# A change to a kernel

A Trainium2 kernel in raw Bass. Each change is traced through the code before it is run; then its result is given, and at the end why.

## The inputs

From the reference program:

~~~python
kernel_name = 'mk_xattn_seq_d1_seqx_r4_33b51e'
~~~

The reference program's inputs, by name, type and shape:

~~~text
x: float32 [8, 512, 512]
ctx_2048: float32 [8, 1601, 512]
L0_xattn_ln1_w: float32 [512]
L0_xattn_ln1_b: float32 [512]
L0_xattn_ln2_w: float32 [512]
L0_xattn_ln2_b: float32 [512]
L0_xattn_maa_x: float32 [512]
L0_xattn_maa_w: float32 [512]
L0_xattn_maa_k: float32 [512]
L0_xattn_maa_v: float32 [512]
L0_xattn_maa_r: float32 [512]
L0_xattn_maa_g: float32 [512]
L0_xattn_maa_w1: float32 [512, 160]
L0_xattn_maa_w2: float32 [5, 32, 512]
L0_xattn_time_decay: float32 [512]
L0_xattn_decay_w1: float32 [512, 64]
L0_xattn_decay_w2: float32 [64, 512]
L0_xattn_faaaa: float32 [32, 16, 1]
L0_xattn_Wr: float32 [512, 512]
L0_xattn_Wk: float32 [512, 512]
L0_xattn_Wv: float32 [512, 512]
L0_xattn_Wg: float32 [512, 512]
L0_xattn_Wo: float32 [512, 512]
L0_xattn_gn_w: float32 [512]
L0_xattn_gn_b: float32 [512]
L0_xattn_fmaa_k: float32 [512]
L0_xattn_fmaa_r: float32 [512]
L0_xattn_fWk: float32 [512, 512]
L0_xattn_fWr: float32 [512, 512]
L0_xattn_fWv: float32 [512, 512]
~~~

## The kernel

This version passes the check below. Parts that the changes do not touch are left out, as marked.

~~~python
from contextlib import ExitStack
import numpy as np
import concourse.bass as bass
from concourse import mybir
F32 = mybir.dt.float32
BF16 = mybir.dt.bfloat16
ALU = mybir.AluOpType
ACT = mybir.ActivationFunctionType
P = 128
BATCH, T, C = 8, 512, 512
HEAD = 16
EPS = 1e-5
G = C // P
TILES = T // P
HG = P // HEAD
J4 = 4
SLOTS = HEAD // 2
LORA = 32
DECAY = 64
KINDS = ("w", "k", "v", "r", "g")
# ... lines 21 to 35 stand in the diff
        self.read = [None, None]
    def take(self, read_sem=None, value=None, per_row=None):
        at = self.n % 2
        self.n += 1
        free, self.read[at] = self.read[at], (read_sem, value, per_row)
# ... lines 41 to 52 left out
def wait(eng, sem, value):
    if isinstance(value, int) and value <= 0:
        return
    eng.wait_ge(sem, value)
def rows_done(b, ahead):
    return min(b + ahead + 1, BATCH) if isinstance(b, int) else b + ahead + 1
def build(nc, dram, out):
    with ExitStack() as ctx:
        def sb(name, shape, dt=F32):
            return ctx.enter_context(nc.sbuf_tensor(name, shape, dt))
# ... lines 63 to 66 left out
        W = {n: sb(f"W_{n}", [P, G, C]) for n in BIG}
        small = {n: sb(f"c_{n}", dram[n].shape, dram[n].dtype) for n in SMALL}
        vecs = small["vecs"]
# ... lines 70 to 72 left out
        def vec(name, c):
            return vecs[:, VECS.index(name), c:c + 1]
        bufA = sb("bufA", [P, TILES, C])
        bufB = sb("bufB", [P, G, T + 1])
        bufD = sb("bufD", [P, G, T])
        x1 = sb("x1", [P, TILES, C])
        mixed = {k: sb(f"mixed_{k}", [P, G, T]) for k in "kvrg"}
# ... lines 80 to 87 stand in the diff
        act_tmp = sb("act_tmp", [P, T])
# ... lines 89 to 95 stand in the diff
        yg = sb("yg", [P, G, T])
        ps_bc = [psum("ps_bc0"), psum("ps_bc1")]
# ... lines 98 to 100 left out
        big_in = {n: sem(f"{n}_in") for n in BIG}
        small_in, x_in, res_in, out_stored = sem("small_in"), sem("x_in"), sem("res_in"), sem("out_stored")
        stack_in = [sem("stack_in0"), sem("stack_in1")]
        consts_set = sem("consts_set")
        a_full, d_full = sem("a_full"), sem("d_full")
        bc_full, kv_set, s0_set, scan_set, rs_set, red_done = map(
            sem, ("bc_full", "kv_set", "s0_set", "scan_set", "rs_set", "red_done"))
        k_set, r_set, v_set, e_set, w_set, gp_set, th_set, gate_set = map(
            sem, ("k_set", "r_set", "v_set", "e_set", "w_set", "gp_set", "th_set", "gate_set"))
        vhi_set, vrest_set, vmid_set, vlo_set = map(sem, ("vhi_set", "vrest_set", "vmid_set", "vlo_set"))
        diag_set, diag_full, dv_set, y_set, cen_full, yc_set, sq_set, var_full = map(
            sem, ("diag_set", "diag_full", "dv_set", "y_set", "cen_full", "yc_set", "sq_set", "var_full"))
        gsd_set, grs_set, yn_set, z_set, yg_set = map(sem, ("gsd_set", "grs_set", "yn_set", "z_set", "yg_set"))
        ln_stats, ln_aggr, ln_sd, ln_rs, ln_norm, ln_out, ln_edge = (
            {n: sem(f"ln{n}_{name}") for n in (1, 2)}
            for name in ("stats", "aggr", "sd", "rs", "norm", "out", "edge"))
        sx_set, xxx_set, t_set, mul_set, mix_set, td_set = map(
            sem, ("sx_set", "xxx_set", "t_set", "mul_set", "mix_set", "td_set"))
        x1_set, sxc_set, xk_set, xr_set, rth_set, rr_set, relu_set, kk_set, rk_set, sum_set = map(
            sem, ("x1_set", "sxc_set", "xk_set", "xr_set", "rth_set", "rr_set", "relu_set", "kk_set", "rk_set",
                  "sum_set"))
        x_rows = dram["x"].rearrange("b (n p) c -> b p n c", p=P)
        out_rows = out.rearrange("b (n p) c -> b p n c", p=P)
        def stack_loaded(b, g):
            return STACK * (2 * b + g // 2 + 1)
        block = ctx.enter_context(nc.Block())
# ... lines 127 to 172 left out
        def _(pe):
# ... lines 174 to 179 left out
            def product(dst, lhs, rhs):
                for c in range(G):
                    last = nc.tensor.matmul(dst, lhs(c), rhs(c), start=(c == 0), stop=(c == G - 1))
                return last
            def transposes(n, b):
                pe.wait_ge(ln_norm[n], TILES * (b + 1))
                for c in range(G):
                    dst = bank_of(a_banks, ln_out[n], G * b + c + 1, G)
                    for t in range(TILES):
                        last = nc.tensor.transpose(dst[:, P * t:P * t + P], bufA[:, t, P * c:P * c + P],
                                                   small["ident"][:])
                    last.then_inc(a_full, 1)
            def low_rank(b):
                pe.wait_ge(xxx_set, G * (b + 1))
# ... lines 194 to 208 stand in the diff
            def decay(b):
                pe.wait_ge(mix_set, MULS * b + G)
                for h in range(2):
                    dst = bank_of(a_banks, td_set, 2 * b + h + 1, 2)
                    product(dst[0:DECAY, 0:T // 2], lambda c: small["dec1"][:, c, :],
                            lambda c: bufA[:, c, T // 2 * h:T // 2 * (h + 1)]).then_inc(a_full, 1)
            def project(b, g, kind):
                s = G * b + g
                cols = slice(P * g, P * g + P)
                read_sem = {"v": vhi_set, "k": k_set, "w": e_set, "r": r_set, "g": th_set}[kind]
# ... lines 219 to 225 stand in the diff
                    last = product(dst[:, :], lambda c: w[:, c, cols], lambda c: mixed[kind][:, c, :])
                last.then_inc(a_full, 1)
            def broadcast(b, g, j):
                wait(pe, kv_set, (G * b + g) * HEAD + j - 1)
                nc.tensor.matmul(ps_bc[j % 2][:, :], small["sel_v"][:, j % J4, :],
                                 v_stack[:, g % 2, j // J4, :], start=True, stop=True).then_inc(bc_full, 1)
            def reduce(b, g, i):
                s = G * b + g
                pe.wait_ge(rs_set, SLOTS * s + i + 1)
                if i == 0:
                    wait(pe, y_set, s)
                for e in range(2):
# ... lines 238 to 244 stand in the diff
                wait(pe, gsd_set, s)
                nc.tensor.matmul(ps_f[:, :], small["ones"][:], diag[:, :], start=True, stop=True).then_inc(diag_full, 1)
            def centre(s):
                pe.wait_ge(y_set, s + 1)
                nc.tensor.matmul(ps_f[:, :], small["center"][:], fin_y[:, :], start=True, stop=True).then_inc(cen_full, 1)
            def variance(s):
                pe.wait_ge(sq_set, s + 1)
                nc.tensor.matmul(ps_f[:, :], small["avg"][:], fin_s[:, :], start=True, stop=True).then_inc(var_full, 1)
            def out_proj(b, t):
                dst = bank_of(d_banks, x1_set, TILES * b + t + 1, TILES)
                pe.wait_ge(yg_set, G * (b + 1))
                product(dst[:, :], lambda c: yg[:, c, P * t:P * t + P], lambda c: W["Wo"][:, c, :]).then_inc(d_full, 1)
            def receptance(b, t):
                dst = bank_of(a_banks, rth_set, TILES * b + t + 1, TILES)
                pe.wait_ge(xr_set, G * (b + 1))
                product(dst[:, :], lambda c: bufD[:, c, P * t:P * t + P], lambda c: W["fWr"][:, c, :]).then_inc(a_full, 1)
            def key(b, f):
                dst = bank_of(a_banks, relu_set, G * b + f + 1, G)
                pe.wait_ge(xk_set, G * (b + 1))
                product(dst[:, :], lambda c: W["fWk"][:, c, P * f:P * f + P], lambda c: bufA[:, c, :]).then_inc(a_full, 1)
            def value(b, t):
                dst = bank_of(d_banks, rk_set, TILES * b + t + 1, TILES)
# ... lines 267 to 333 stand in the diff
            with pe.Fori(1, BATCH - 1) as b:
                a_banks.enter(b)
# ... lines 336 to 354 left out
        def _(act):
            banks = Banks(ps_a, ACT_JOBS)
            def job():
                src, number, _ = banks.take()
                act.wait_ge(a_full, number)
                return src
            def norm_sd(n, b):
                act.wait_ge(ln_aggr[n], TILES * (b + 1))
                nc.scalar.activation(sd[n][:, :], mv[n][:, :, 1], ACT.Sqrt, bias=eps[:, :]).then_inc(ln_sd[n], 1)
            def norm_out(n, b):
# ... lines 365 to 369 left out
                for c in range(G):
                    src = job()
                    nc.scalar.activation(bufB[:, c, 1:T + 1], src[:, :], ACT.Identity, bias=vec(f"ln{n}_b", c),
                                         scale=vec(f"ln{n}_w", c)).then_inc(ln_out[n], 1)
# ... lines 374 to 384 stand in the diff
                src = job()
                if kind == "v":
                    wait(act, dv_set, s - 1)
                    nc.scalar.activation(pv[:, par, :], src[:, :], ACT.Copy).then_inc(v_set, 1)
# ... lines 389 to 396 left out
                elif kind == "k":
                    wait(act, kv_set, HEAD * (s - 1))
                    wait(act, diag_set, s - 1)
                    nc.scalar.activation(pk[:, par, :], src[:, :], ACT.Copy).then_inc(k_set, 1)
                elif kind == "r":
                    wait(act, rs_set, SLOTS * (s - 1))
# ... lines 403 to 417 stand in the diff
                nc.scalar.activation(v_mid[:, :], v_rest[:, :], ACT.Copy).then_inc(vmid_set, 1)
            def centred(s):
                act.wait_ge(cen_full, s + 1)
                nc.scalar.activation(fin_y[:, :], ps_f[:, :], ACT.Copy).then_inc(yc_set, 1)
                wait(act, yn_set, s)
                nc.scalar.activation(fin_s[:, :], ps_f[:, :], ACT.Square).then_inc(sq_set, 1)
            def group_sd(s):
                act.wait_ge(var_full, s + 1)
                nc.scalar.activation(fin_s[:, :], ps_f[:, :], ACT.Sqrt, bias=eps[:, :]).then_inc(gsd_set, 1)
            def group_affine(s, g):
                act.wait_ge(yn_set, s + 1)
                nc.scalar.activation(fin_y[:, :], fin_y[:, :], ACT.Identity, bias=half_gn[:, 1, g:g + 1],
                                     scale=half_gn[:, 0, g:g + 1]).then_inc(z_set, 1)
            def receptance(b, t):
                nc.scalar.activation(bufB[:, t, 0:T], job()[:, :], ACT.Tanh, scale=0.5).then_inc(rth_set, 1)
                act.wait_ge(rth_set, TILES * b + t + 1)
                nc.scalar.activation(bufB[:, t, 0:T], bufB[:, t, 0:T], ACT.Identity, bias=half[:, :],
                                     scale=0.5).then_inc(rr_set, 1)
            def key(b, f):
# ... lines 437 to 490 stand in the diff
                row(b, True, True)
            banks.leave()
            last = BATCH - 1
            row(last, True, False)
# ... lines 495 to 504 left out
        def _(dve):
            banks = Banks(ps_d, DVE_JOBS)
            def job():
                src, number, _ = banks.take()
# ... lines 509 to 518 stand in the diff
                    nc.vector.tensor_tensor(two[:, e, 1:T + 1], ps_bc[e][:, :], pk[:, par, :], ALU.mult)\
                        .then_inc(kv_set, 1)
                if i == 0:
                    dve.wait_ge(w_set, s + 1)
# ... lines 523 to 538 left out
            def sum_y(s):
                dve.wait_ge(red_done, SLOTS * (s + 1))
                dve.wait_ge(dv_set, s + 1)
                wait(dve, yg_set, s)
                nc.vector.tensor_tensor(fin_y[:, :], ps_y[:, :], diag[:, :], ALU.add).then_inc(y_set, 1)
            def group_rs(s):
                dve.wait_ge(gsd_set, s + 1)
                nc.vector.reciprocal(fin_s[:, :], fin_s[:, :]).then_inc(grs_set, 1)
            def gate_silu(b, g):
                dve.wait_ge(th_set, G * b + g + 1)
                nc.vector.scalar_tensor_tensor(gate[:, g % 2, :], act_tmp[:, :], 1.0, gate[:, g % 2, :],
                                               ALU.add, ALU.mult).then_inc(gate_set, 1)
            def norm_stats(n, src, b, t):
                nc.vector.bn_stats(stats[n][:, t, :], src[:, t, :]).then_inc(ln_stats[n], 1)
            def norm_aggr(n, b):
                dve.wait_ge(ln_stats[n], TILES * (b + 1))
                nc.vector.memset(wait_carrier[:, :], 0.0)
                for t in range(TILES):
                    nc.vector.bn_aggr(mv[n][:, t, :], stats[n][:, t, :]).then_inc(ln_aggr[n], 1)
            def norm(n, src, b):
# ... lines 559 to 562 left out
                    dve.wait_ge(td_set, 2 * rows_done(b, 1))
                for t in range(TILES):
                    nc.vector.tensor_scalar(bufA[:, t, :], src[:, t, :], mv[n][:, t, 0:1], sd[n][:, t:t + 1],
                                            ALU.subtract, ALU.mult).then_inc(ln_norm[n], 1)
            def low_rank_in(b):
                wait(dve, th_set, G * b)
                for c in range(G):
                    dve.wait_ge(sx_set, G * b + c + 1)
                    nc.vector.scalar_tensor_tensor(xxx[:, c, :], bufD[:, c, :], vec("maa_x", c), bufB[:, c, 1:T + 1],
                                                   ALU.mult, ALU.add).then_inc(xxx_set, 1)
            def mixes(b, kind):
                if kind == "w":
                    dve.wait_ge(ln_out[1], G * (b + 1))
# ... lines 576 to 583 left out
            def residual(b, t):
                if t == 0:
                    dve.wait_ge(res_in, 16 * (b + 1))
                src = job()
# ... lines 588 to 602 stand in the diff
            def value(b, t):
                dve.wait_ge(rr_set, TILES * b + t + 1)
# ... lines 605 to 651 stand in the diff
            n = VECS.index("gn_w")
            nc.vector.tensor_scalar(half_gn[:, :, :], vecs[:, n:n + 2, :], 0.5, None, ALU.mult).then_inc(consts_set, 1)
            dve.wait_ge(x_in, 16)
            for t in range(TILES):
                norm_stats(1, bufA, 0, t)
# ... lines 657 to 665 stand in the diff
                row(b, True, True)
            banks.leave()
            last = BATCH - 1
            row(last, True, False)
# ... lines 670 to 680 left out
        def _(pool):
            def read_out(b, g, i):
                s = G * b + g
# ... lines 684 to 697 stand in the diff
                pool.wait_ge(grs_set, s + 1)
                nc.gpsimd.tensor_tensor(fin_y[:, :], fin_y[:, :], fin_s[:, :], ALU.mult).then_inc(yn_set, 1)
            def gated_y(b, g):
                s = G * b + g
                pool.wait_ge(z_set, s + 1)
                pool.wait_ge(gate_set, s + 1)
                if g == 0:
                    wait(pool, x1_set, TILES * b)
                nc.gpsimd.tensor_tensor(yg[:, g, :], fin_y[:, :], gate[:, g % 2, :], ALU.mult).then_inc(yg_set, 1)
            def edge(n, b):
                if n == 1:
                    wait(pool, mix_set, MULS * b)
                    wait(pool, sum_set, TILES * (b - 1))
                else:
                    pool.wait_ge(mix_set, MULS * rows_done(b, 1))
                nc.gpsimd.tensor_copy(bufB[:, :, 0], small["states"][:, b, n - 1, :]).then_inc(ln_edge[n], 1)
            def shift(n, b, done):
# ... lines 715 to 720 left out
                for c in range(G):
                    pool.wait_ge(ln_out[n], G * b + c + 1)
                    nc.gpsimd.tensor_tensor(bufD[:, c, :], bufB[:, c, 0:T], bufB[:, c, 1:T + 1], ALU.subtract)\
                        .then_inc(done, 1)
            def mixes(b, kind):
                for c in range(G):
# ... lines 727 to 774 stand in the diff
            last = BATCH - 1
            row(last, True, False)
            normalise_y(G * BATCH - 1)
# ... lines 778 to 785 stand in the diff
    import ml_dtypes
    import concourse.bacc as bacc
    from concourse.bass_utils import run_bass_kernel_spmd
    a = {k.replace("L0_xattn_", ""): np.asarray(v) for k, v in inputs.items()}
# ... lines 790 to 797 left out
    eye, row, col = np.eye(P, dtype=np.float32), np.arange(P)[:, None], np.arange(P)[None, :]
    same_head = (row % HG == col % HG).astype(np.float32)
    arrays = {
        "x": a["x"],
# ... lines 802 to 810 stand in the diff
        "sel_r": np.stack([(np.arange(32)[None, :] == HG * jj + row // HEAD) for jj in range(J4)], axis=1)
        .astype(np.float32),
        "ones": (row // HEAD == col % HG).astype(np.float32),
        "avg": same_head / HEAD,
# ... lines 815 to 823 left out
    dram = {n: nc.dram_tensor(f"in_{n}", v.shape, mybir.dt.from_np(v.dtype), kind="ExternalInput").ap()
# ... lines 825 to 829 left out
~~~

## The check

Each version is built for the chip and then run in the instruction-level simulator with its race detector on. The run must end, and the outputs must be finite and agree with the reference within bounds. A version can fail by a data race, a semaphore race, a deadlock, NaN or inf, wrong values, a read of memory that it has not written, or a refusal by the build. The simulator fills memory that was never written with NaN and refuses most reads of bytes that still belong to an earlier tile.

## Change 1, to the kernel above

~~~diff
--- before.py
+++ after.py
@@ -21,15 +21,31 @@
 VECS = ("ln1_w", "ln1_b", "ln2_w", "ln2_b", "maa_x", "maa_w", "maa_k", "maa_v", "maa_r", "maa_g",
         "time_decay", "faaaa", "gn_w", "gn_b", "fmaa_k", "fmaa_r")
 BIG = ("Wv", "Wk", "Wr", "Wg", "Wo", "fWr", "fWk", "fWv")
-SMALL = ("vecs", "lora1", "lora2", "lora2g", "dec1", "dec2", "ident", "sel_v", "sel_r", "ones",
+SMALL = ("vecs", "lora1", "lora2", "dec1", "second", "ident", "sel_v", "sel_r", "ones",
          "avg", "center", "states", "s0")
 MIX_ORDER = ("w", "v", "k", "r", "g")
 MULS = len(KINDS) * G
 STACK = 3 * J4 * 16
 ACT_JOBS = 5 * G + 2 * G + 2 + 2 + TILES + G
 DVE_JOBS = MULS + 2 * TILES
-PROJECT_AT = {"v": 0, "k": 1, "w": 2, "r": 3, "g": 4}
-PROJECT_LAST = {"v": 4, "k": 5, "w": 6, "r": 7, "g": 7}
+PROJECTIONS = {
+    0: [(0, 1, "v")], 1: [(0, 1, "k")], 2: [(0, 1, "w")], 3: [(0, 0, "g")], 5: [(0, 1, "r")],
+    8: [(0, 2, "v"), (0, 1, "g")], 9: [(0, 2, "k")], 10: [(0, 2, "w"), (0, 2, "r")], 11: [(0, 2, "g")],
+    17: [(0, 3, "v")], 18: [(0, 3, "k")], 19: [(0, 3, "w")], 20: [(0, 3, "r")], 21: [(0, 3, "g")],
+    26: [(1, 0, "v")], 28: [(1, 0, "k")], 29: [(1, 0, "w")], 30: [(1, 0, "r")],
+}
+MIX_AT = {0: "g", 23: "w", 24: "v", 25: "k", 27: "r"}
+OUT_AT = {6: (0, 1), 7: (2, 3)}
+RECEPTANCE_AT = {12: (0, 1), 13: (2, 3)}
+KEY_AT = {14: (0, 1), 15: (2, 3)}
+VALUE_AT = {16: (0, 1), 17: (2,), 18: (3,)}
+TOTAL_AT = {17: (0, 1), 18: (2,), 19: (3,)}
+LN2_NORM, LN2_TRANSPOSE, LN2_SHIFT, CHANNEL_MIX = 8, 9, 10, 11
+LN1_STATS, LN1_NORM, LN1_TRANSPOSE, LN1_SHIFT, LOW_RANK_IN, LOW_RANK, DECAY_AT = 17, 18, 19, 20, 21, 22, 25
+STATE_BUF = [i % 3 for i in range(SLOTS)]
+STATE_AGO = [2, 2, 5] + [3] * (SLOTS - 3)
+def projections(b, slot, more):
+    return [(b + ahead, g, kind) for ahead, g, kind in PROJECTIONS.get(slot, ()) if more or not ahead]
 class Banks:
     def __init__(self, banks, jobs_per_row):
         self.banks, self.jobs, self.n, self.loop = banks, jobs_per_row, 0, 0
@@ -80,8 +96,8 @@
         mixed["w"] = bufA
         xxx = mixed["g"]
         t4 = sb("t4", [P, T])
-        tg = sb("tg", [LORA, T])
-        td = sb("td", [DECAY, T])
+        tanhs = sb("tanhs", [DECAY + LORA, T])
+        td, tg = tanhs[0:DECAY, :], tanhs[DECAY:DECAY + LORA, :]
         stats, mv, sd = ({n: sb(f"{name}{n}", shape) for n in (1, 2)} for name, shape in
                          (("stats", [P, TILES, 6]), ("mv", [P, TILES, 2]), ("sd", [P, TILES])))
         pk, pr, pv, pw, gate = (sb(n, [P, 2, T]) for n in ("pk", "pr", "pv", "pw", "gate"))
@@ -89,7 +105,7 @@
         v_hi, v_mid, v_lo = (sb(n, [P, T], BF16) for n in ("v_hi", "v_mid", "v_lo"))
         v_rest = sb("v_rest", [P, T])
         v_stack = sb("v_stack", [3 * 32, 2, J4, T], BF16)
-        state = sb("state", [P, 2, 2, T + 1])
+        state = sb("state", [P, 3, 2, T + 1])
         diag = sb("diag", [P, T])
         fin_y = sb("fin_y", [P, T])
         fin_s = sb("fin_s", [P, T])
@@ -194,15 +210,16 @@
                 dst = bank_of(a_banks, t_set, 2 * b + 1, 2)
                 product(dst[:, :], lambda c: small["lora1"][:, c, 0:P], lambda c: xxx[:, c, :]).then_inc(a_full, 1)
                 dst = bank_of(a_banks, t_set, 2 * b + 2, 2)
-                product(dst[0:LORA, :], lambda c: small["lora1"][:, c, P:P + LORA],
+                product(dst[DECAY:DECAY + LORA, :], lambda c: small["lora1"][:, c, P:P + LORA],
                         lambda c: xxx[:, c, :]).then_inc(a_full, 1)
-            def mixes(b, kind):
+            def mixes(b, kind, chunks):
                 f = KINDS.index(kind)
-                pe.wait_ge(t_set, 2 * (b + 1))
-                for c in range(G):
+                if chunks[0] == 0:
+                    pe.wait_ge(t_set, 2 * (b + 1))
+                for c in chunks:
                     dst = bank_of(d_banks, mul_set, MULS * b + G * MIX_ORDER.index(kind) + c + 1, MULS)
                     if kind == "g":
-                        lhs, rhs = small["lora2g"][:, P * c:P * c + P], tg[:, :]
+                        lhs, rhs = small["second"][DECAY:DECAY + LORA, P * c:P * c + P], tg
                     else:
                         lhs, rhs = small["lora2"][LORA * f:LORA * f + LORA, P * c:P * c + P], t4[LORA * f:LORA * f + LORA, :]
                     nc.tensor.matmul(dst[:, :], lhs, rhs, start=True, stop=True).then_inc(d_full, 1)
@@ -219,7 +236,7 @@
                 dst = bank_of(a_banks, read_sem, s + 1, G)
                 if kind == "w":
                     pe.wait_ge(td_set, 2 * (b + 1))
-                    last = nc.tensor.matmul(dst[:, :], small["dec2"][:, cols], td[:, :], start=True, stop=True)
+                    last = nc.tensor.matmul(dst[:, :], small["second"][0:DECAY, cols], td, start=True, stop=True)
                 else:
                     pe.wait_ge(mix_set, MULS * b + G * (MIX_ORDER.index(kind) + 1))
                     w = W["W" + kind]
@@ -238,7 +255,7 @@
                     j = 2 * i + e
                     q = j // J4
                     last = nc.tensor.matmul(ps_y[32 * q:32 * q + 32, :], small["sel_r"][:, j % J4, :],
-                                            state[:, i % 2, e, 0:T], start=(j % J4 == 0), stop=(j % J4 == J4 - 1))
+                                            state[:, STATE_BUF[i], e, 0:T], start=(j % J4 == 0), stop=(j % J4 == J4 - 1))
                 last.then_inc(red_done, 1)
             def diagonal(s):
                 pe.wait_ge(diag_set, s + 1)
@@ -267,67 +284,67 @@
                 pe.wait_ge(kk_set, G * (b + 1))
                 product(dst[:, :], lambda c: bufD[:, c, P * t:P * t + P], lambda c: W["fWv"][:, c, :]).then_inc(d_full, 1)
             def row(b, prev, more):
-                for g in range(G):
+                for slot in range(G * SLOTS):
+                    g, i = divmod(slot, SLOTS)
                     s = G * b + g
-                    for i in range(SLOTS):
-                        if i == 0:
-                            pe.wait_ge(stack_in[g % 2], stack_loaded(b, g))
-                        broadcast(b, g, 2 * i)
-                        broadcast(b, g, 2 * i + 1)
-                        if i > 0:
-                            reduce(b, g, i - 1)
-                        elif g > 0:
-                            reduce(b, g - 1, SLOTS - 1)
-                        elif prev:
-                            reduce(b - 1, G - 1, SLOTS - 1)
-                        if (g > 0 or prev) and i == 1:
-                            centre(s - 1)
-                        if g < G - 1:
-                            for kind in [k for k, at in PROJECT_AT.items() if at == i]:
-                                project(b, g + 1, kind)
-                        elif more:
-                            for kind in [k for k, at in PROJECT_LAST.items() if at == i]:
-                                project(b + 1, 0, kind)
-                        if (g > 0 or prev) and i == 2:
-                            variance(s - 1)
-                        if i == 6:
-                            diagonal(s)
-                        if prev and g == 0 and i >= 5:
-                            for t in ((0,), (1,), (2, 3))[i - 5]:
-                                out_proj(b - 1, t)
-                        if prev and g == 1 and i == 1:
-                            transposes(2, b - 1)
-                        if prev and g == 1 and i in (4, 5):
-                            receptance(b - 1, 2 * (i - 4))
-                            receptance(b - 1, 2 * (i - 4) + 1)
-                        if prev and g == 1 and i in (6, 7):
-                            key(b - 1, 2 * (i - 6))
-                            key(b - 1, 2 * (i - 6) + 1)
-                        if prev and g == 2 and i < TILES:
-                            value(b - 1, i)
-                        if more and g == 2 and i == 4:
-                            transposes(1, b + 1)
-                        if more and g == 2 and i == 6:
-                            low_rank(b + 1)
-                        if more and g == 2 and i == 7:
-                            mixes(b + 1, "w")
-                        if more and g == 3 and i < 4:
-                            mixes(b + 1, MIX_ORDER[i + 1])
-                        if more and g == 3 and i == 1:
-                            decay(b + 1)
+                    finish = g > 0 or prev
+                    if i == 0:
+                        pe.wait_ge(stack_in[g % 2], stack_loaded(b, g))
+                    broadcast(b, g, 2 * i)
+                    broadcast(b, g, 2 * i + 1)
+                    if i == 6:
+                        diagonal(s)
+                    kind = MIX_AT.get(slot)
+                    mix = kind and (more or kind == "g")
+                    if mix:
+                        mixes(b + (kind != "g"), kind, (0, 1))
+                    if prev:
+                        for t in OUT_AT.get(slot, ()):
+                            out_proj(b - 1, t)
+                        for t in RECEPTANCE_AT.get(slot, ()):
+                            receptance(b - 1, t)
+                        for f in KEY_AT.get(slot, ()):
+                            key(b - 1, f)
+                        for t in VALUE_AT.get(slot, ()):
+                            value(b - 1, t)
+                    if more and slot == LOW_RANK:
+                        low_rank(b + 1)
+                    if more and slot == DECAY_AT:
+                        decay(b + 1)
+                    for at in projections(b, slot, more):
+                        project(*at)
+                    if finish and i == 1:
+                        centre(s - 1)
+                    if finish and i == 2:
+                        variance(s - 1)
+                    if prev and slot == LN2_TRANSPOSE:
+                        transposes(2, b - 1)
+                    if more and slot == LN1_TRANSPOSE:
+                        transposes(1, b + 1)
+                    if mix:
+                        mixes(b + (kind != "g"), kind, (2, 3))
+                    if i > 0:
+                        reduce(b, g, i - 1)
+                    elif g > 0:
+                        reduce(b, g - 1, SLOTS - 1)
+                    elif prev:
+                        reduce(b - 1, G - 1, SLOTS - 1)
             pe.wait_ge(small_in, 16 * len(SMALL))
             transposes(1, 0)
             low_rank(0)
-            mixes(0, "w")
-            mixes(0, "v")
-            mixes(0, "k")
+            mixes(0, "w", range(G))
+            mixes(0, "v", range(G))
             decay(0)
-            mixes(0, "r")
-            mixes(0, "g")
-            for kind in PROJECT_LAST:
-                if kind != "w":
-                    pe.wait_ge(big_in["W" + kind], 16)
-                project(0, 0, kind)
+            mixes(0, "k", range(G))
+            pe.wait_ge(big_in["Wv"], 16)
+            project(0, 0, "v")
+            mixes(0, "r", range(G))
+            project(0, 0, "w")
+            pe.wait_ge(big_in["Wk"], 16)
+            project(0, 0, "k")
+            pe.wait_ge(big_in["Wr"], 16)
+            project(0, 0, "r")
+            pe.wait_ge(big_in["Wg"], 16)
             row(0, False, True)
             for n in ("Wo", "fWr", "fWk", "fWv"):
                 pe.wait_ge(big_in[n], 16)
@@ -374,11 +391,11 @@
             def low_rank(b):
                 wait(act, mul_set, MULS * b)
                 nc.scalar.activation(t4[:, :], job()[:, :], ACT.Tanh).then_inc(t_set, 1)
-                nc.scalar.activation(tg[:, :], job()[0:LORA, :], ACT.Tanh).then_inc(t_set, 1)
+                nc.scalar.activation(tg, job()[DECAY:DECAY + LORA, :], ACT.Tanh).then_inc(t_set, 1)
             def decay(b):
                 wait(act, e_set, G * b)
                 for h in range(2):
-                    nc.scalar.activation(td[:, T // 2 * h:T // 2 * (h + 1)], job()[0:DECAY, 0:T // 2],
+                    nc.scalar.activation(tanhs[0:DECAY, T // 2 * h:T // 2 * (h + 1)], job()[0:DECAY, 0:T // 2],
                                          ACT.Tanh).then_inc(td_set, 1)
             def project(b, g, kind):
                 s, par = G * b + g, g % 2
@@ -403,15 +420,14 @@
                     wait(act, diag_set, s - 1)
                     nc.scalar.activation(pr[:, par, :], src[:, :], ACT.Copy).then_inc(r_set, 1)
                 elif kind == "w":
-                    wait(act, gate_set, s)
-                    nc.scalar.activation(act_tmp[:, :], src[:, :], ACT.Exp, bias=vec("time_decay", g)).then_inc(e_set, 1)
+                    wait(act, scan_set, HEAD * (s - 1))
+                    nc.scalar.activation(pw[:, par, :], src[:, :], ACT.Exp, bias=vec("time_decay", g)).then_inc(e_set, 1)
                     act.wait_ge(e_set, s + 1)
-                    wait(act, scan_set, HEAD * (s - 1))
-                    nc.scalar.activation(pw[:, par, :], act_tmp[:, :], ACT.Exp, scale=-1.0).then_inc(w_set, 1)
+                    nc.scalar.activation(pw[:, par, :], pw[:, par, :], ACT.Exp, scale=-1.0).then_inc(w_set, 1)
                 else:
                     wait(act, yg_set, s - 1)
                     nc.scalar.activation(gate[:, par, :], src[:, :], ACT.Copy).then_inc(gp_set, 1)
-                    act.wait_ge(w_set, s + 1)
+                    wait(act, gate_set, s)
                     nc.scalar.activation(act_tmp[:, :], src[:, :], ACT.Tanh, scale=0.5).then_inc(th_set, 1)
             def v_middle(s):
                 act.wait_ge(vrest_set, s + 1)
@@ -437,54 +453,51 @@
                 if f == 0:
                     act.wait_ge(rth_set, TILES * (b + 1))
                 nc.scalar.activation(bufD[:, f, :], job()[:, :], ACT.Relu).then_inc(relu_set, 1)
+                act.wait_ge(relu_set, G * b + f + 1)
+                nc.scalar.activation(bufD[:, f, :], bufD[:, f, :], ACT.Square).then_inc(kk_set, 1)
             def row(b, prev, more):
-                for g in range(G):
+                for slot in range(G * SLOTS):
+                    g, i = divmod(slot, SLOTS)
                     s = G * b + g
-                    for i in range(SLOTS):
-                        if (g > 0 or prev) and i == 1:
-                            centred(s - 1)
-                        if (g > 0 or prev) and i == 4:
-                            group_affine(s - 1, (g - 1) % G)
-                        if g < G - 1:
-                            for kind in [k for k, at in PROJECT_AT.items() if at == i]:
-                                project(b, g + 1, kind)
-                            if i == PROJECT_AT["v"] + 1:
-                                v_middle(s + 1)
-                        elif more:
-                            for kind in [k for k, at in PROJECT_LAST.items() if at == i]:
-                                project(b + 1, 0, kind)
-                            if i == PROJECT_LAST["v"] + 1:
-                                v_middle(s + 1)
-                        if (g > 0 or prev) and i == 2:
-                            group_sd(s - 1)
-                        if prev and g == 1 and i == 0:
+                    finish = g > 0 or prev
+                    if finish and i == 5:
+                        group_affine(s - 1, (g - 1) % G)
+                    if prev:
+                        if slot == LN2_NORM - 1:
                             norm_sd(2, b - 1)
-                        if prev and g == 1 and i == 1:
-                            norm_out(2, b - 1)
-                        if prev and g == 1 and i in (4, 5):
-                            receptance(b - 1, 2 * (i - 4))
-                            receptance(b - 1, 2 * (i - 4) + 1)
-                        if prev and g == 1 and i in (6, 7):
-                            key(b - 1, 2 * (i - 6))
-                            key(b - 1, 2 * (i - 6) + 1)
-                        if more and g == 2 and i == 3:
-                            norm_sd(1, b + 1)
-                        if more and g == 2 and i == 4:
-                            norm_out(1, b + 1)
-                        if more and g == 2 and i == 6:
-                            low_rank(b + 1)
-                        if more and g == 3 and i == 1:
-                            decay(b + 1)
+                        for t in RECEPTANCE_AT.get(slot, ()):
+                            receptance(b - 1, t)
+                        for f in KEY_AT.get(slot, ()):
+                            key(b - 1, f)
+                    if more and slot == LN1_NORM - 1:
+                        norm_sd(1, b + 1)
+                    if more and slot == LOW_RANK:
+                        low_rank(b + 1)
+                    if more and slot == DECAY_AT:
+                        decay(b + 1)
+                    for row_, group, kind in projections(b, slot - 1, more):
+                        if kind == "v":
+                            v_middle(G * row_ + group)
+                    for at in projections(b, slot, more):
+                        project(*at)
+                    if finish and i == 1:
+                        centred(s - 1)
+                    if finish and i == 2:
+                        group_sd(s - 1)
+                    if prev and slot == LN2_TRANSPOSE:
+                        norm_out(2, b - 1)
+                    if more and slot == LN1_TRANSPOSE:
+                        norm_out(1, b + 1)
             act.wait_ge(small_in, 16 * len(SMALL))
             act.wait_ge(consts_set, 3)
             norm_sd(1, 0)
             norm_out(1, 0)
             low_rank(0)
             decay(0)
-            for kind in PROJECT_LAST:
+            project(0, 0, "v")
+            v_middle(0)
+            for kind in "wkr":
                 project(0, 0, kind)
-                if kind == "v":
-                    v_middle(0)
             row(0, False, True)
             with act.Fori(1, BATCH - 1) as b:
                 banks.enter(b)
@@ -509,10 +522,10 @@
                 dve.wait_ge(d_full, number)
                 return src
             def pair(b, g, i):
-                s, par, two = G * b + g, g % 2, state[:, i % 2]
+                s, par, two = G * b + g, g % 2, state[:, STATE_BUF[i]]
                 if i == 0:
                     dve.wait_ge(k_set, s + 1)
-                wait(dve, red_done, SLOTS * s + i - 1)
+                wait(dve, red_done, SLOTS * s + i + 1 - STATE_AGO[i])
                 nc.vector.tensor_copy(two[:, :, 0], small["s0"][:, b, g, 2 * i:2 * i + 2]).then_inc(s0_set, 1)
                 for e in range(2):
                     dve.wait_ge(bc_full, HEAD * s + 2 * i + e + 1)
@@ -588,15 +601,16 @@
                 nc.vector.tensor_tensor(x1[:, t, :], src[:, :], x1[:, t, :], ALU.add).then_inc(x1_set, 1)
                 dve.wait_ge(x1_set, TILES * b + t + 1)
                 norm_stats(2, x1, b, t)
-            def channel_mix(b, name, into, done):
-                for c in range(G):
+            def channel_mix(b, name, into, done, chunks=range(G)):
+                for c in chunks:
                     if name == "fmaa_k":
                         dve.wait_ge(sxc_set, G * b + c + 1)
                     nc.vector.scalar_tensor_tensor(into[:, c, :], bufD[:, c, :], vec(name, c), bufB[:, c, 1:T + 1],
                                                    ALU.mult, ALU.add).then_inc(done, 1)
-            def key_mix(b):
-                dve.wait_ge(ln_out[2], G * (b + 1))
-                channel_mix(b, "fmaa_k", bufA, xk_set)
+            def key_mix(b, chunks=range(G)):
+                if chunks[0] == 0:
+                    dve.wait_ge(ln_out[2], G * (b + 1))
+                channel_mix(b, "fmaa_k", bufA, xk_set, chunks)
             def receptance_mix(b):
                 dve.wait_ge(xk_set, G * (b + 1))
                 channel_mix(b, "fmaa_r", bufD, xr_set)
@@ -605,47 +619,48 @@
                 src = job()
                 nc.vector.tensor_tensor(bufB[:, t, 0:T], src[:, :], bufB[:, t, 0:T], ALU.mult).then_inc(rk_set, 1)
             def row(b, prev, more):
-                for g in range(G):
+                for slot in range(G * SLOTS):
+                    g, i = divmod(slot, SLOTS)
                     s = G * b + g
-                    for i in range(SLOTS):
-                        pair(b, g, i)
-                        if (g > 0 or prev) and i == 0:
-                            sum_y(s - 1)
-                        if (g > 0 or prev) and i == 3:
-                            group_rs(s - 1)
-                        if i == 5:
-                            diagonal(b, g)
-                        if i == 7:
-                            diagonal_v(b, g)
-                        if g < G - 1 and i == PROJECT_AT["g"] + 1:
-                            gate_silu(b, g + 1)
-                        if g == G - 1 and more and i == PROJECT_LAST["g"]:
-                            gate_silu(b + 1, 0)
-                        if prev and g == 0 and i >= 5:
-                            for t in ((0,), (1,), (2, 3))[i - 5]:
-                                residual(b - 1, t)
-                        if prev and g == 1 and i == 0:
+                    finish = g > 0 or prev
+                    pair(b, g, i)
+                    if finish and i == 1:
+                        sum_y(s - 1)
+                    if finish and i == 3:
+                        group_rs(s - 1)
+                    if i == 5:
+                        diagonal(b, g)
+                    if i == 7:
+                        diagonal_v(b, g)
+                    for row_, group, kind in projections(b, slot - 1, more):
+                        if kind == "g":
+                            gate_silu(row_, group)
+                    kind = MIX_AT.get(slot)
+                    if kind and (more or kind == "g"):
+                        mixes(b + (kind != "g"), kind)
+                    if prev:
+                        for t in OUT_AT.get(slot, ()):
+                            residual(b - 1, t)
+                        if slot == LN2_NORM - 1:
                             norm_aggr(2, b - 1)
+                        if slot == LN2_NORM:
                             norm(2, x1, b - 1)
-                        if prev and g == 1 and i == 2:
-                            key_mix(b - 1)
-                        if prev and g == 1 and i == 3:
+                        if slot == CHANNEL_MIX - 1:
+                            key_mix(b - 1, (0, 1))
+                        if slot == CHANNEL_MIX:
+                            key_mix(b - 1, (2, 3))
                             receptance_mix(b - 1)
-                        if prev and g == 2 and i < TILES:
-                            value(b - 1, i)
-                        if more and g == 2 and i == 3:
-                            dve.wait_ge(x_in, 16 * (b + 2))
-                            for t in range(TILES):
-                                norm_stats(1, bufA, b + 1, t)
-                            norm_aggr(1, b + 1)
-                        if more and g == 2 and i == 4:
-                            norm(1, bufA, b + 1)
-                        if more and g == 2 and i == 5:
-                            low_rank_in(b + 1)
-                        if more and g == 2 and i == 7:
-                            mixes(b + 1, "w")
-                        if more and g == 3 and i < 4:
-                            mixes(b + 1, MIX_ORDER[i + 1])
+                        for t in VALUE_AT.get(slot, ()):
+                            value(b - 1, t)
+                    if more and slot == LN1_STATS:
+                        dve.wait_ge(x_in, 16 * (b + 2))
+                        for t in range(TILES):
+                            norm_stats(1, bufA, b + 1, t)
+                        norm_aggr(1, b + 1)
+                    if more and slot == LN1_NORM:
+                        norm(1, bufA, b + 1)
+                    if more and slot == LOW_RANK_IN:
+                        low_rank_in(b + 1)
             nc.vector.memset(eps[:, :], EPS).then_inc(consts_set, 1)
             nc.vector.memset(half[:, :], 0.5).then_inc(consts_set, 1)
             dve.wait_ge(small_in, 16 * len(SMALL))
@@ -657,9 +672,8 @@
             norm_aggr(1, 0)
             norm(1, bufA, 0)
             low_rank_in(0)
-            for kind in MIX_ORDER:
+            for kind in MIX_ORDER[:-1]:
                 mixes(0, kind)
-            gate_silu(0, 0)
             row(0, False, True)
             with dve.Fori(1, BATCH - 1) as b:
                 banks.enter(b)
@@ -684,14 +698,14 @@
                 if i == 0:
                     pool.wait_ge(r_set, s + 1)
                 pool.wait_ge(scan_set, HEAD * s + 2 * i + 2)
-                nc.gpsimd.tensor_tensor(state[:, i % 2, :, 0:T], state[:, i % 2, :, 0:T],
+                nc.gpsimd.tensor_tensor(state[:, STATE_BUF[i], :, 0:T], state[:, STATE_BUF[i], :, 0:T],
                                         pr[:, g % 2, :].unsqueeze(1).to_broadcast([P, 2, T]), ALU.mult)\
                     .then_inc(rs_set, 1)
-            def v_parts(b, g):
-                s = G * b + g
+            def v_less_first(s, g):
                 pool.wait_ge(vhi_set, s + 1)
                 wait(pool, vlo_set, s)
                 nc.gpsimd.tensor_tensor(v_rest[:, :], pv[:, g % 2, :], v_hi[:, :], ALU.subtract).then_inc(vrest_set, 1)
+            def v_third(s):
                 pool.wait_ge(vmid_set, s + 1)
                 nc.gpsimd.tensor_tensor(v_lo[:, :], v_rest[:, :], v_mid[:, :], ALU.subtract).then_inc(vlo_set, 1)
             def normalise_y(s):
@@ -727,48 +741,44 @@
                     pool.wait_ge(mul_set, MULS * b + G * MIX_ORDER.index(kind) + c + 1)
                     nc.gpsimd.tensor_tensor(mixed[kind][:, c, :], mixed[kind][:, c, :], bufB[:, c, 1:T + 1], ALU.add)\
                         .then_inc(mix_set, 1)
-            def square(b, f):
-                pool.wait_ge(relu_set, G * b + f + 1)
-                nc.gpsimd.tensor_tensor(bufD[:, f, :], bufD[:, f, :], bufD[:, f, :], ALU.mult).then_inc(kk_set, 1)
             def total(b, t):
                 pool.wait_ge(rk_set, TILES * b + t + 1)
                 nc.gpsimd.tensor_tensor(x1[:, t, :], x1[:, t, :], bufB[:, t, 0:T], ALU.add).then_inc(sum_set, 1)
             def row(b, prev, more):
-                for g in range(G):
+                for slot in range(G * SLOTS):
+                    g, i = divmod(slot, SLOTS)
                     s = G * b + g
-                    for i in range(SLOTS):
-                        read_out(b, g, i)
-                        if g < G - 1 and i == PROJECT_AT["v"]:
-                            v_parts(b, g + 1)
-                        if g == G - 1 and more and i == PROJECT_LAST["v"]:
-                            v_parts(b + 1, 0)
-                        if (g > 0 or prev) and i == 3:
-                            normalise_y(s - 1)
-                        if i == 4 and g > 0:
-                            gated_y(b, g - 1)
-                        if i == 4 and g == 0 and prev:
-                            gated_y(b - 1, G - 1)
-                        if prev and g == 1 and i == 1:
-                            edge(2, b - 1)
-                            shift(2, b - 1, sxc_set)
-                        if prev and g == 1 and i in (6, 7):
-                            square(b - 1, 2 * (i - 6))
-                            square(b - 1, 2 * (i - 6) + 1)
-                        if prev and g == 2 and i < TILES:
-                            total(b - 1, i)
-                        if more and g == 2 and i == 4:
-                            edge(1, b + 1)
-                            shift(1, b + 1, sx_set)
-                        if more and g == 2 and i == 7:
-                            mixes(b + 1, "w")
-                        if more and g == 3 and i < 4:
-                            mixes(b + 1, MIX_ORDER[i + 1])
+                    finish = g > 0 or prev
+                    read_out(b, g, i)
+                    if finish and i == 4:
+                        normalise_y(s - 1)
+                    if finish and i == 5:
+                        gated_y(*((b, g - 1) if g > 0 else (b - 1, G - 1)))
+                    for row_, group, kind in projections(b, slot - 1, more):
+                        if kind == "v":
+                            v_third(G * row_ + group)
+                    for row_, group, kind in projections(b, slot, more):
+                        if kind == "v":
+                            v_less_first(G * row_ + group, group)
+                    kind = MIX_AT.get(slot)
+                    if kind and (more or kind == "g"):
+                        mixes(b + (kind != "g"), kind)
+                    if prev and slot == LN2_SHIFT:
+                        edge(2, b - 1)
+                        shift(2, b - 1, sxc_set)
+                    if prev:
+                        for t in TOTAL_AT.get(slot, ()):
+                            total(b - 1, t)
+                    if more and slot == LN1_SHIFT:
+                        edge(1, b + 1)
+                        shift(1, b + 1, sx_set)
             pool.wait_ge(small_in, 16 * len(SMALL))
             edge(1, 0)
             shift(1, 0, sx_set)
-            for kind in MIX_ORDER:
+            for kind in MIX_ORDER[:-1]:
                 mixes(0, kind)
-            v_parts(0, 0)
+            v_less_first(0, 0)
+            v_third(0)
             row(0, False, True)
             with pool.Fori(1, BATCH - 1) as b:
                 row(b, True, True)
@@ -778,8 +788,6 @@
             gated_y(last, G - 1)
             edge(2, last)
             shift(2, last, sxc_set)
-            for f in range(G):
-                square(last, f)
             for t in range(TILES):
                 total(last, t)
 def kernel(**inputs):
@@ -802,9 +810,8 @@
         "vecs": np.stack([channel_major(vectors[n]) for n in VECS], axis=1),
         "lora1": chunks(a["maa_w1"]),
         "lora2": a["maa_w2"][:4].reshape(4 * LORA, C),
-        "lora2g": a["maa_w2"][4],
         "dec1": chunks(a["decay_w1"]),
-        "dec2": a["decay_w2"],
+        "second": np.concatenate([a["decay_w2"], a["maa_w2"][4]]),
         "ident": eye,
         "sel_v": np.stack([((np.arange(96)[:, None] % 32) == HG * jj + col // HEAD) for jj in range(J4)], axis=1)
         .astype(ml_dtypes.bfloat16),
~~~

### Trace

**Step 1, the hunks in order.**
- Tables: `dec2` and `lora2g` merge into `second`. `PROJECT_AT`/`PROJECT_LAST` give way to `PROJECTIONS`, indexed by slot 0..31. `MIX_AT`, `OUT_AT` and similar tables are new, as are `STATE_BUF` and `STATE_AGO`.
- SBUF: `tanhs` [96, T] holds `td` and `tg`; `state` grows to three buffers.
- PE `low_rank`/`mixes`: output partitions 64:96, chunked mixes.
- PE `project`: `second[0:DECAY]`. `reduce`: `STATE_BUF[i]`.
- PE `row` and prologue: new order; mix "g" moves to slot 0 of its own row.
- ACT: `tg` at 64:96; the decay exponential runs in place in `pw`; the tanh waits on `gate_set`; the relu is squared on ACT; new `row`.
- DVE: `pair` uses three state buffers; `key_mix` is split; new `row`.
- Pool: `v_parts` is split, `square` removed, normalise at i = 4, gated at i = 5.
- Host arrays: `second` is concatenated.

**Step 2, operands and space.** Is the 64:96 placement legal? `second[64:96]` and `tg` both start at partition 64 with 32 rows, and `dst[64:96]` starts on a quadrant boundary. The Trainium skill's TensorE page asks for operand and output starts at 0/32/64/96, so this holds. ACT reads PSUM 64:96 and writes SBUF 64:96. `second` is 64 + 32 = 96 rows, with decay first, matching both slices. Space: `state` grows by 2*513*4 = 4104 bytes per partition. `tg`+`td` → `tanhs` frees 2048 and `lora2g`+`dec2` → `second` frees 2048, for a net of about +8 bytes. Nothing here refuses the build.

**Step 3, state rotation.** The buffers for i = 0..7 are 0,1,2,0,1,2,0,1. Does `red_done >= SLOTS*s + i + 1 - STATE_AGO[i]` cover reuse?
- i = 0: buffer 0 was last used by the previous group's i = 6, number 8s-1; the wait is 8s-1.
- i = 1: previous i = 7, number 8s; the wait is 8s.
- i = 2: previous i = 5, number 8s-2; the wait is 8s-2.
- i = 3: the same group's i = 0, number 8s+1; the wait is 8s+1.

Each reduce waits on `rs_set`, so Pool's readout is also covered. For progress, pair 1 needs reduce 7 of the previous group, which PE issues at the end of slot i = 0. The rotation is exact.

**Step 4, bank jobs.** The `ACT_JOBS` per loop row are 20 projections (5+6+5+4), 8 transposes, 2 low_rank, 2 decay, 4 receptance and 4 key, giving 40 as declared. Within a slot PE issues receptance, key, low_rank, decay, projections, transposes; ACT takes them in that same order. DVE jobs are 20 + 4 + 4 = 28, and no mix slot (0, 23, 24, 25, 27) shares a slot with OUT or VALUE. The sequences pair up. The body of `Banks` is partly left out.

**Step 5, mix "g" in slot 0.** PE issues chunks 0,1, later chunks 2,3, which need DVE's reads of 0,1. DVE does `pair(b,g,0)` first, fed by the two broadcasts PE issued at the slot's top, then `mixes`. Pool does `read_out` and then its mixes. PE reaches `project(b,0,"g")` in slot 3 with `mix_set` at 20(b+1) attainable. This closes.

**Step 6, finish chain for group s-1.** Slot i = 0 ends with reduce 7. At i = 1 DVE runs `pair`, then `sum_y`; PE `centre` follows on `y_set`; ACT `centred`. At i = 2 come `variance` and `group_sd`, at i = 3 `group_rs`, at i = 4 Pool `normalise_y`, and at i = 5 ACT `group_affine` and Pool `gated_y`. The chain itself advances, but its last two members now stand at i = 5, one slot later than before.

**Step 7, who waits on that chain?** ACT's "g" branch has `wait(act, yg_set, s - 1)` before writing `gate[:, par, :]`. Each entry has to be checked against the slot where the required `gated_y` becomes possible.
- (b,0,"g"), slot 3: needs 4b-1, `gated_y(b-1,2)`, previous row's slot 29. Available.
- (b,1,"g"), slot 8: needs 4b, `gated_y(b-1,3)`, slot 5. Available; for row 0 the wait is 0 and is skipped.
- (b,2,"g"), slot 11: s = 4b+2, needs 4b+1, which is `gated_y(b,0)`. Pool issues it at g = 1, i = 5, slot 13.
- (b,3,"g"), slot 21: needs 4b+2, `gated_y(b,1)`, slot 21; `group_affine` heads that ACT slot, so it can proceed.

The third entry needs following.

**Step 8, row 0 by hand.** At slot 11 ACT executes `project(0, 2, "g")`: s = 2, par = 0, `wait(act, yg_set, 1)`. The value is a positive integer, so the wait is emitted. The first `yg_set` increment comes from `gated_y(0, 0)`, whose first line is `pool.wait_ge(z_set, 1)`. `z_set` is incremented only in `group_affine`, an ACT instruction. In row 0 its first call is at `finish and i == 5`: slot 5 has g = 0 and `prev` False, so it does not run, and the first is slot 13. ACT's queue is in order, so slot 13 stands behind the blocked slot-11 wait. The cycle is ACT slot 11 → `yg_set` → Pool → `z_set` → ACT slot 13. Could another call raise `yg_set` early? Pool's `row` has only the `i == 5` call, and the prologue has none. Could the wait be spurious? No: `gate[:,0]` still holds group 0's gate, which `gated_y(0,0)` reads. The old order put "g" at i = 4, right after `group_affine` at i = 4, so it had no such cycle.

**Step 9, anything earlier than slot 11?**
- `pw`: the in-place second Exp waits `e_set s+1`, and the first waits `scan_set` 16(s-1). At slot 10, s = 2, that is 16, reached in slot 7.
- `pv` at slot 8 waits `dv_set` 1 from slot 7; `pk` at slot 9 waits `kv_set` 16 and `diag_set` 1; `pr` at slot 10 waits `rs_set` 8. All are reached.
- `act_tmp`: the tanh for s = 1 at slot 8 waits `gate_set` 1, done by `gate_silu` at slot 4. It is the only remaining user of `act_tmp`, since Exp left it.
- v splitting: `v_less_first` runs in the projection's slot, with `v_middle` and `v_third` one slot later, each behind its semaphore.
- The relu square on ACT waits `relu_set` and counts `kk_set` in place of Pool. It is not reached in row 0.

No unordered pair shows in the printed lines before ACT stops. The DMA lines for the stacks are left out.

**Step 10, weighing.** The cycle in step 8 does not depend on timing and is met in the very first row. DVE later starves at `gate_silu(0,2)` in slot 12 on `th_set`, so the other engines stop too. Any doubt over later rows ranks behind it. The run is expected never to end.

Verdict before the run: it deadlocks (chance of passing: 3 in 100).

### Result

The version deadlocked.

~~~text
DeadlockException: Deadlock detected!
simulate(): machine quiescent with 20 timeline(s) still parked — deadlock:
  core 0 I-122: parked on SemWait { wait: SyncWait { sync_type: semaphore, id: 131, ant_name: Some("vhi_set"), wait_mode: sem_ge_imm, wait_value: Some(4), wait_reg: None }, receive_overhead_ns: 0 }
  core 0 I-2474: parked on SemWait { wait: SyncWait { sync_type: semaphore, id: 147, ant_name: Some("yg_set"), wait_mode: sem_ge_imm, wait_value: Some(1), wait_reg: None }, receive_overhead_ns: 8 }
  core 0 I-3362: parked on SemWait { wait: SyncWait { sync_type: semaphore, id: 129, ant_name: Some("th_set"), wait_mode: sem_ge_imm, wait_value: Some(3), wait_reg: None }, receive_overhead_ns: 7 }
  core 0 I-5386: parked on SemWait { wait: SyncWait { sync_type: semaphore, id: 120, ant_name: Some("scan_set"), wait_mode: sem_ge_imm, wait_value: Some(28), wait_reg: None }, receive_overhead_ns: 35 }
[cut]
~~~

## Trying a fix

Step 8 found it. The line on `yg_set` 1 is ACT's slot-11 wait; `th_set` 3 is DVE's `gate_silu(0, 2)`; `scan_set` 28 is Pool's `read_out(0, 1, 5)`. The list is cut. The other "g" entries stand late enough; only slot 11 must move.

~~~diff
--- before.py
+++ after.py
@@ -31,5 +31,5 @@
 PROJECTIONS = {
     0: [(0, 1, "v")], 1: [(0, 1, "k")], 2: [(0, 1, "w")], 3: [(0, 0, "g")], 5: [(0, 1, "r")],
-    8: [(0, 2, "v"), (0, 1, "g")], 9: [(0, 2, "k")], 10: [(0, 2, "w"), (0, 2, "r")], 11: [(0, 2, "g")],
+    8: [(0, 2, "v"), (0, 1, "g")], 9: [(0, 2, "k")], 10: [(0, 2, "w"), (0, 2, "r")], 13: [(0, 2, "g")],
     17: [(0, 3, "v")], 18: [(0, 3, "k")], 19: [(0, 3, "w")], 20: [(0, 3, "r")], 21: [(0, 3, "g")],
     26: [(1, 0, "v")], 28: [(1, 0, "k")], 29: [(1, 0, "w")], 30: [(1, 0, "r")],
~~~

At slot 13 `group_affine` precedes the projection on ACT, and Pool's `gated_y(b, 0)` needs only that slot's pair. `gate_silu` follows at slot 14, before `gate_set` is needed at slot 21. PE and ACT both place the job after receptance, and the total stays 40. The main risk is hidden: DVE waits for `x_in` at slot 17, and the left-out DMA order may put a stack load ahead of it. Chance of passing: 72 in 100.

The patched version passed the check.

The run confirms the cause and the patch in the simulator; it was not run on a chip. The patch cures the fault: the wait keeps its count and now stands, in ACT's queue, behind the `group_affine` that Pool's `gated_y` needs. With `gate_silu(0, 2)` moved to slot 14, DVE's slot-13 pair no longer stands behind it either. It gives up two slots of lead for group 2's gate. Slot 14 would keep the same order, untested. "needs only that slot's pair" is false: `gated_y` also waits on `z_set`, `gate_set` and `x1_set`. The feared `x_in` stall, a guess, did not occur.

## Why change 1 failed

While an in-order queue is held at a wait, nothing behind that wait runs, so the wait never ends if the increment it needs depends on an instruction behind it. The Trainium skill's page "PSUM — Partial Sum Buffer" gives ScalarE a strict FIFO queue, so a chip should hang too (not run).

The trace in hindsight. The forecast was right, and step 8 decided it. Step 10's `gate_silu(0,2)` is confirmed as well. One phrase is false: step 9 calls the tanh the only remaining user of `act_tmp`. In the printed lines it is the only remaining writer; DVE's `gate_silu` still reads it, and that read is why the tanh waits on `gate_set`. The slip does not touch the verdict. Recounted and agreeing: the state waits 8s-1, 8s, 8s-2 and 8s+1, the 40 ACT jobs, the 28 DVE jobs, and the four `yg_set` targets of step 7. Step 8 left out one link: Pool parks in `read_out` before it can reach the `z_set` wait, so a second cycle runs through DVE. Step 4 leaned on the partly omitted `Banks` body, and step 9 left the stack DMA open. The failing run settled neither for later rows; the patched version passed with both unchanged.

To carry over. When a slot table moves a producer later or its consumer earlier, compute the count of each wait that the move touches, in the first row and in the later ones. Check that the increment it needs does not depend, directly or through other engines, on an instruction that stands behind the wait in the same in-order queue.
